# A change to a kernel

A Trainium2 kernel in raw Bass. Each change is traced through the code before it is run; then its result is given, and at the end why.

## The inputs

From the reference program:

~~~python
kernel_name = 'mk_xattn_ffn_d1_seqx_r2_1772a6'
~~~

The reference program's inputs, by name, type and shape:

~~~text
x: float32 [4, 2048, 512]
ctx_1024: float32 [4, 154, 512]
L0_xattn_Wq: float32 [1024, 512]
L0_xattn_Wk: float32 [512, 512]
L0_xattn_Wv: float32 [256, 512]
L0_xattn_Wo: float32 [512, 512]
L0_xattn_lam: float32 []
L0_xattn_g: float32 [512]
L0_ffn_ln1_g: float32 [512]
L0_ffn_ln1_b: float32 [512]
L0_ffn_w1: float32 [2048, 512]
L0_ffn_b1: float32 [2048]
L0_ffn_ln2_g: float32 [2048]
L0_ffn_ln2_b: float32 [2048]
L0_ffn_w2: float32 [512, 2048]
L0_ffn_b2: float32 [512]
~~~

## The kernel

This version passes the check below. Parts that the changes do not touch are left out, as marked.

~~~python
import math
from contextlib import ExitStack
import concourse.bass as bass
from concourse import mybir
F32 = mybir.dt.float32
F16 = mybir.dt.float16
ALU = mybir.AluOpType
ACT = mybir.ActivationFunctionType
AX = mybir.AxisListType
P = 128
D = 512
KD = D // P
BATCH, T, S = 4, 2048, 154
H, KV, DH = 16, 8, 32
HID = 2048
JH = HID // P
TB = 512
TT = TB // P
NBLK = BATCH * T // TB
BLK_PER_BATCH = T // TB
UNITS = 2 * H
KUNITS = 2 * KV
QM = UNITS * DH // P
# ... lines 24 to 29 left out
WSCALE = 256.0
ASCALE = 16.0
EPS = 1e-5
LAMBDA_INIT = 0.8 - 0.6 * math.exp(-0.3 * 12)
UPB = 3
TBLK = -(-UNITS // UPB)
NT = TT * TBLK
# ... lines 37 to 43 stand in the diff
    "q3 t30 t31 q4 ys r0 m0 yr q5 m1 q6 q7 yt m2 m3").split()]
MSHARE = [range(0, 8), range(8, 20), range(20, 32), range(32, NT)]
QLATE = 6
WCHUNK = 4
TFIRST = 1
TLAST = TFIRST + -(-NT // TSTEP) - 1
PAIR = 2 * UPT
QDMA = 3 * UPT * 16
def key_unit(slot):
    u = UPT * ORDER[slot // UPT] + slot % UPT
    return u // H * KV + (u % H) // (H // KV)
def maxima_beside(j):
    first = TSTEP * (j - TFIRST)
    return list(range(max(first, 0), max(min(first + TSTEP, NT), 0)))
def wait(eng, sem, c, per, k):
    if isinstance(c, int) and c * per + k <= 0:
        return
    eng.wait_ge(sem, c * per + k)
def build(nc, x, ctx, wq, wk, wv, wo, lam, g, ln1_g, ln1_b, w1, b1, ln2_g, ln2_b, w2, b2, out):
    x_blk = x.rearrange("b t d -> (b t) d").rearrange("(c s p) d -> c p s d", s=TT, p=P)
    out_blk = out.rearrange("b t d -> (b t) d").rearrange("(c s p) d -> c p s d", s=TT, p=P)
    k_store = nc.dram_tensor("k_store", (STKM, KUNITS, BATCH, SPAD), F16, kind="Internal").ap()
    v_store = nc.dram_tensor("v_store", (BATCH, P, KV * DH + QM // 2 * P), F32, kind="Internal").ap()
    VM = KV * DH
    with ExitStack() as es:
        def sb(name, shape, dt):
            return es.enter_context(nc.sbuf_tensor(name, shape, dt))
        def sem(name):
# ... lines 72 to 77 stand in the diff
        w1T, w2T = sb("w1T", [P, KD, HID], F16), sb("w2T", [P, JH, D], F16)
        ident, ident16 = sb("ident", [P, P], F32), sb("ident16", [P, P], F16)
        ones, ones_rest = sb("ones", [P, P], F32), sb("ones_rest", [P, P], F32)
        neghalf = sb("neghalf", [P, TT], F32)
# ... lines 82 to 88 left out
        wabs, wmean = sb("wabs", [P, 2, WCHUNK], F32), sb("wmean", [P, 2], F32)
        wtotal = sb("wtotal", [P, 2], F32)
        wscale, wstep = sb("wscale", [P, 2], F32), sb("wstep", [P, 2], F32)
        b1ln16 = sb("b1ln16", [P, KD, 2], F16)
        g2_row, out_const = sb("g2_row", [P, D], F32), sb("out_const", [P, D], F32)
        k_max, k_att = sb("k_max", [P, KUNITS, SPAD], F16), sb("k_att", [P, KUNITS, SPAD], F16)
        v_att = sb("v_att", [P, VM + QM // 2 * P], F32)
        stack_raw = sb("stack_raw", [P, UNITS * TB // 2], F32)
        stack = stack_raw[:].bitcast(F16).rearrange("p (u t) -> p u t", u=UNITS)
        ctxT = stack_raw[:, 0:KD * BATCH * S].rearrange("p (k b s) -> p k b s", k=KD, b=BATCH)
        o1 = KD * BATCH * S
# ... lines 100 to 106 stand in the diff
        w2n = arena[:, JH * D:2 * JH * D].rearrange("p (r h) -> p r h", r=KD)
        cut = [0]
        def part(words):
            cut[0] += words
            assert cut[0] <= 2 * HID * D // P
            return arena[:, cut[0] - words:cut[0]]
        x_in = part(TT * D).rearrange("p (s d) -> p s d", s=TT)
        q32 = part(2 * TB).rearrange("p (b t) -> p b t", b=2)
        xrows16 = part(KD * TB).bitcast(F16).rearrange("p (e k t) -> p e k t", e=2, k=KD)
        xhat = part(TT * D).rearrange("p (s d) -> p s d", s=TT)
        x_res = part(TT * D).rearrange("p (s d) -> p s d", s=TT)
        probs_words = 2 * 5 * TB
        probs_raw = part(probs_words)
        probs = probs_raw.rearrange("p (b n t) -> p b n t", b=2, n=5)
        gelu_t = probs_raw[:, 0:2 * TB].rearrange("p (b t) -> p b t", b=2)
        gsq_t = probs_raw[:, 2 * TB:4 * TB].rearrange("p (b t) -> p b t", b=2)
        gg16 = probs_raw[:, 4 * TB:7 * TB].bitcast(F16).rearrange("p (b e t) -> p b e t", b=3, e=2)
# ... lines 124 to 126 left out
        q16 = sb("q16", [P, 2, 2, TB], F16)
# ... lines 128 to 146 left out
        negmaxT = sb("negmaxT", [2 * UNITS, TB], F16)
        stats = sb("stats", [P, 2, TT, 6], F32)
        gate = sb("gate", [P, 1], F32)
        table = sb("table", [P, 2], F32)
        mv = sb("mv", [P, 2, TT, 2], F32)
        var = sb("var", [P, 4, TT], F32)
        rstd = sb("rstd", [P, 4, TT], F32)
# ... lines 154 to 156 left out
        s_ident0, s_ident, s_consts = sem("ident_zero"), sem("ident_ready"), sem("consts_ready")
        s_vec, s_vect, s_vecc = sem("vectors_loaded"), sem("vectors_transposed"), sem("vectors_copied")
        s_w = [sem(f"ffn_weights_loaded{n}") for n in range(2 * WCHUNK)]
        s_stage = [sem(f"stage_loaded{n}") for n in range(NSTG)]
        s_tile, s_tile_hi, s_tile_out = sem("tile_transposed"), sem("tile_hi"), sem("tile_out")
        s_gcol = sem("g_scaled")
        s_kv, s_k_hi, s_k_lo = sem("kv_product"), sem("k_hi"), sem("k_lo")
# ... lines 164 to 169 stand in the diff
        s_b1ln, s_l2, s_pick, s_lnrow, s_lncopy, s_spread, s_bias, s_rows = (sem(n) for n in (
            "b1ln_split", "ln2_split", "pick_ready", "ln2_product", "ln2_copied", "ln2_spread", "bias_ready", "rows_ready"))
        s_xin, s_xres, s_kmax, s_katt, s_vatt = (sem(n) for n in (
            "x_in_loaded", "x_res_loaded", "k_max_loaded", "k_att_loaded", "v_att_loaded"))
        s_st1, s_ag1, s_var1, s_rstd1, s_xhat1 = (sem(n) for n in (
            "ln1_stats", "ln1_aggr", "ln1_var", "ln1_rstd", "ln1_rows"))
        s_xt, s_xt_hi, s_xt_lo = sem("x_transposed"), sem("x_hi"), sem("x_lo")
        s_q, s_q_hi, s_q_lo = sem("q_product"), sem("q_hi"), sem("q_lo")
        s_pair_seen = sem("q_pair_seen")
        s_qst = [sem("even_pair_stacked"), sem("odd_pair_stacked")]
        s_t, s_tmax, s_nmhi, s_nmlo, s_nmt, s_nmc, s_nmst = (sem(n) for n in (
            "row_scores", "row_max", "negmax_hi", "negmax_lo", "negmax_transposed", "negmax_copied", "negmax_stacked"))
        s_s, s_p, s_pv, s_ol1, s_o2, s_ol2, s_inv, s_att = (sem(n) for n in (
            "scores", "probs", "values_done", "first_copied", "second_values_read", "second_read", "inverse_sum", "attn_ready"))
        s_q32, s_y, s_diff = sem("q_copied"), sem("ffn_out_read"), sem("attn_unscaled")
        s_att_hi, s_att_lo, s_sq, s_sqsum = sem("attn_hi"), sem("attn_lo"), sem("attn_square"), sem("attn_square_sum")
        s_rms, s_var2, s_rstd2, s_rsc = sem("rms_sum"), sem("rms_var"), sem("rms_rstd"), sem("rms_scaled")
        s_wo, s_mid, s_st2, s_ag2, s_var3, s_rstd3, s_xhat2 = (sem(n) for n in (
            "out_projected", "mid_ready", "ln2_stats", "ln2_aggr", "ln2_var", "ln2_rstd", "ln2_rows"))
        s_ht, s_ht_hi, s_ht_lo = sem("h_transposed"), sem("h_hi"), sem("h_lo")
        s_f1, s_gelu, s_gsq, s_gg_hi, s_gg_lo, s_acc = (sem(n) for n in (
            "hidden", "gelu", "gelu_square", "gelu_hi", "gelu_lo", "gelu_summed"))
        s_f2, s_sums, s_gln, s_rstd4, s_const, s_out, s_stored = (sem(n) for n in (
            "ffn_out", "gelu_sums", "gelu_ln_step", "gelu_rstd", "const_added", "out_ready", "out_stored"))
        s_gstep, s_gscaled, s_shift = sem("gelu_ln_small_step"), sem("gelu_ln_scaled"), sem("shift_added")
        tiles = [(ctx[b, r:r + n, :], n, "ctx", (b, r)) for b in range(BATCH) for r, n in ((0, P), (P, SR))]
        tiles += [(wk[r * P:(r + 1) * P, :], P, "wk", r) for r in range(D // P)]
        tiles += [(wv[r * P:(r + 1) * P, :], P, "wv", r) for r in range(VM // P)]
        tiles += [(wq[r * P:(r + 1) * P, :], P, "wq", r) for r in range(QM)]
        tiles += [(wo[r * P:(r + 1) * P, :], P, "wo", r) for r in range(KD)]
        N_KV_TILES = 2 * BATCH + D // P + VM // P
        KGRP = [(m, pair) for m in range(KUNITS * DH // P) for pair in range(BATCH // 2)]
# ... lines 202 to 218 stand in the diff
            r, q = divmod(n - JH, KD)
            return w2n[:, r, q * D:(q + 1) * D], 1
        block = es.enter_context(nc.Block())
        @block.sync
        def _(sp):
# ... lines 224 to 229 left out
            def setup():
                for n, (src, rows, _, _) in enumerate(tiles):
                    if n >= NSTG:
                        sp.wait_ge(s_tile, n - NSTG + 1)
                    sp.dma_start(stage[0:rows, n % NSTG, :], src).then_inc(s_stage[n % NSTG], 16)
                    if n == 3:
                        for at, (src, n_rows) in zip(vec_at, vec_src):
                            sp.dma_start(vec_rows[at:at + n_rows, :], src.rearrange("(k p) -> k p", p=P)).then_inc(s_vec, 16)
                        sp.dma_start(neglam[:], lam.rearrange("(a b) -> a b", a=1).broadcast_to([P, 1])).then_inc(s_vec, 16)
                        sp.dma_start(out_const[:], b2.rearrange("(a d) -> a d", a=1).broadcast_to([P, D])).then_inc(s_vec, 16)
                    c = n - WFIRST
                    if 0 <= c < WCHUNK:
                        sp.dma_start(w1n[:, c * JH // WCHUNK:(c + 1) * JH // WCHUNK, :], w1.rearrange(
                            "(c r p) d -> c p r d", p=P, c=WCHUNK)[c]).then_inc(s_w[c], 16)
                    elif WCHUNK <= c < 2 * WCHUNK:
                        r = c - WCHUNK
                        sp.dma_start(w2n[:, r, :], w2.rearrange("(r p) h -> r p h", p=P)[r]).then_inc(s_w[c], 16)
# ... lines 247 to 258 left out
                for half in range(2):
                    sp.wait_ge(s_kst[half], 16 * 3 * KUNITS // UPT // 2)
                    sp.wait_ge(s_vst[half], 16 * BATCH // 2)
# ... lines 262 to 267 left out
            def load_k_max(c, b):
                wait(sp, s_t, c, NT, 0)
                sp.dma_start(k_max[0:STKM], k_store[:, :, b, :]).then_inc(s_kmax, 16)
            def load_kv_att(c, b):
                wait(sp, s_pv, c, QM, 0)
# ... lines 273 to 277 left out
            def load_x_res(c):
                wait(sp, s_stored, c, 16 * TT, 0)
                sp.dma_start(x_res, x_blk[c]).then_inc(s_xres, 16)
            def stack_queries(c, p, before):
                wait(sp, s_q_lo, c, QM, 2 * p + 2)
                if before is not None:
                    sp.sem_inc(s_pair_seen, 1)
                    wait(sp, s_s, before, 2 * QM, 4 * p + 4)
# ... lines 286 to 295 left out
            def store(c):
                for tt in range(TT):
                    wait(sp, s_out, c, TT, tt + 1)
                    sp.dma_start(out_blk[c][:, tt, :], x_res[:, tt, :]).then_inc(s_stored, 16)
# ... lines 300 to 316 left out
            for p in range(QM // 2):
# ... lines 318 to 326 left out
        def _(pool):
            def setup():
                pool.memset(ident[:], 0.0).then_inc(s_ident0, 1)
                pool.wait_ge(s_ident0, 1)
                pool.affine_select(out=ident[:], in_=ident[:], compare_op=ALU.not_equal, fill=1.0, base=0,
# ... lines 332 to 340 stand in the diff
                pool.tensor_tensor(pair[:, n % 2, 1, :], q32[:, n % 2, :], pair[:, n % 2, 0, :],
                                   ALU.subtract).then_inc(s_q_lo, 1)
            def sum_squares(c, mp):
# ... lines 344 to 346 left out
                if mp == 1:
                    wait(pool, s_rms, c, 1, 0)
                    pool.tensor_tensor(sq_acc[:], attn_sq[:, 0, :], attn_sq[:, 1, :], ALU.add).then_inc(s_sqsum, 1)
                else:
                    wait(pool, s_sqsum, c, KD - 1, mp - 1)
                    pool.tensor_tensor(sq_acc[:], sq_acc[:], attn_sq[:, mp % 2, :], ALU.add).then_inc(s_sqsum, 1)
            def add_constant(c):
                wait(pool, s_xhat2, c, TT, TT)
                for tt in range(TT):
                    ins = pool.tensor_tensor(x_res[:, tt, :], x_res[:, tt, :], out_const[:], ALU.add)
                ins.then_inc(s_const, 1)
            def sum_gelu(c, j):
                wait(pool, s_gsq, c, JH, j + 1)
                if j == 1:
                    wait(pool, s_sums, c, 1, 0)
                    for e, src in ((0, gelu_t), (1, gsq_t)):
                        ins = pool.tensor_tensor(acc[:, e, :], src[:, 0, :], src[:, 1, :], ALU.add)
                else:
                    wait(pool, s_acc, c, JH - 1, j - 1)
                    for e, src in ((0, gelu_t), (1, gsq_t)):
                        ins = pool.tensor_tensor(acc[:, e, :], acc[:, e, :], src[:, j % 2, :], ALU.add)
                ins.then_inc(s_acc, 1)
            def iteration(i, ahead, ahead2):
                for what, n in STEPS:
                    if what == "q" and ahead:
                        q_lo(i + 1, n)
                    elif what == "a":
                        sum_squares(i, n)
                    elif what == "l" and n == 0 and ahead2:
                        power(0, s_var1, s_rstd1, i + 2)
# ... lines 377 to 383 stand in the diff
                add_constant(i)
                for j in range(1, JH):
                    sum_gelu(i, j)
                power(3, s_gln, s_rstd4, i)
# ... lines 388 to 394 left out
            for at, (what, n) in enumerate(PROLOGUE):
# ... lines 396 to 399 left out
                elif what == "xs":
# ... lines 401 to 411 left out
        def _(act):
            def setup():
                act.wait_ge(s_consts, 1)
                act.wait_ge(s_gcol, 1)
                for n, (_, rows, kind, at) in enumerate(tiles):
# ... lines 417 to 421 left out
                    elif kind in ("wk", "wv"):
                        dst = wkT if kind == "wk" else wvT
                        act.copy(dst[:, :, at * P:(at + 1) * P], bank).then_inc(s_tile_hi, 1)
                    elif kind == "wq":
                        act.mul(wqT_hi[:, :, at * P:(at + 1) * P], bank, WSCALE).then_inc(s_tile_hi, 1)
# ... lines 427 to 431 left out
                    for g in keys_beside(n):
# ... lines 433 to 435 left out
                            act.wait_ge(s_kst[m % 2], 16 * 3 * (m // 2))
                        if g == 0:
# ... lines 438 to 443 stand in the diff
                    act.copy(xrows16[:, 0, :, tt * P:(tt + 1) * P],
                             ps[:, tt, :].rearrange("p (k t) -> p k t", k=KD)).then_inc(s_xt_hi, 1)
            def q_hi(c, n):
                p = n // 2
                wait(act, s_q, c, QM, n + 1)
                if n >= 2:
                    wait(act, s_q_lo, c, QM, n - 1)
                if n % 2 == 0:
# ... lines 452 to 458 stand in the diff
                if gi % 2:
                    return
                wait(act, s_pv, c, QM, gi + 1)
                wait(act, s_ol2, c, KD, gi // 2)
                act.copy(o_first, ps[:, B_O, :])
                act.copy(l_first, ps[:, B_L, :]).then_inc(s_ol1, 1)
            def exponentials(c, gi):
                buf = gi % 2
                wait(act, s_s, c, 2 * QM, 2 * gi + 1)
                if gi >= 2:
                    wait(act, s_pv, c, QM, gi - 1)
                act.activation(probs[:, buf, 0:2, :], ps[:, 0:2, :], ACT.Exp).then_inc(s_p, 1)
                wait(act, s_s, c, 2 * QM, 2 * gi + 2)
                act.activation(probs[:, buf, 2:5, :], ps[:, 2:5, :], ACT.Exp).then_inc(s_p, 1)
            def attn_hi(c, mp):
                wait(act, s_att, c, KD, mp + 1)
                act.mul(attn16[:, 0, mp, :], attn[:, mp % 2, :], ASCALE).then_inc(s_att_hi, 1)
# ... lines 476 to 482 left out
            def h_hi(c, ahead):
                wait(act, s_ht, c, 1, 1)
                if ahead:
                    wait(act, s_qst[0], c + 1, QDMA * QM // 4, QDMA * QM // 4)
# ... lines 487 to 525 left out
            for what, n in PROLOGUE:
                if what == "t":
                    act.wait_ge(s_ternT, n + 1)
                    ternary_out(act.copy, n).then_inc(s_ternC, 1)
                elif what == "xt":
                    x_hi(0)
                elif what == "q":
                    if n == 0:
                        for half in range(2):
                            act.wait_ge(s_kst[half], 16 * 3 * KUNITS // UPT // 2)
# ... lines 536 to 544 left out
        def _(dve):
            def setup():
# ... lines 547 to 557 left out
                dve.tensor_scalar(pick[:, 1, :], pick[:, 0, :], -1.0, 1.0, ALU.mult, ALU.add).then_inc(s_pick, 1)
# ... lines 559 to 568 left out
                dve.tensor_scalar(neglam[:], neglam[:], -1.0, None, ALU.mult).then_inc(s_gcol, 1)
                for n, (_, rows, kind, at) in enumerate(tiles):
                    bank = ps[:, n % 4, :].rearrange("p (k r) -> p k r", k=KD)
                    if kind == "wq":
                        dve.wait_ge(s_tile_hi, n + 1)
                        cols = slice(at * P, (at + 1) * P)
                        dve.scalar_tensor_tensor(wqT_lo[:, :, cols], bank, WSCALE, wqT_hi[:, :, cols],
                                                 ALU.mult, ALU.subtract).then_inc(s_tile_out, 1)
                    elif kind == "wo":
                        dve.wait_ge(s_tile_hi, n + 1)
                        cols = slice(at * P, (at + 1) * P)
                        for k in range(KD):
                            ins = dve.scalar_tensor_tensor(woT_lo[:, k, cols], bank[:, k, :], g_col[:, k:k + 1],
                                                           woT_hi[:, k, cols], ALU.mult, ALU.subtract)
                        ins.then_inc(s_tile_out, 1)
                    for g in keys_beside(n):
                        m, pair = KGRP[g]
                        dve.wait_ge(s_k_hi, g + 1)
# ... lines 587 to 598 stand in the diff
                            dve.wait_ge(s_vst[b % 2], 16 * (b // 2))
                        bank = ps[:, 6 + b % 2, :]
                        dve.tensor_copy(v_new[:, b % 2, 0:VM], bank[:, 0:VM]).then_inc(s_vnew, 1)
                        for i in range(UPT):
                            rows = slice(DH * i, DH * i + SR)
                            src = bank[rows, VM:2 * VM].rearrange("p (m e d) -> p m e d", e=2, d=DH)[:, :, i // 2, :]
                            dst = v_new[rows, b % 2, VM:].rearrange("p (m e d) -> p m e d", e=UPT, d=DH)[:, :, i, :]
                            dve.tensor_copy(dst, src).then_inc(s_vnew, 1)
# ... lines 607 to 617 left out
                dve.tensor_reduce(wtotal[:], ps[:, 5, 0:2 * WCHUNK].rearrange("p (w c) -> p w c", w=2), AX.X,
                                  ALU.add).then_inc(s_scale, 1)
                dve.wait_ge(s_scale, 1)
                dve.tensor_scalar(wmean[:], wtotal[:], 1.0 / (HID * D), EPS, ALU.mult, ALU.max).then_inc(s_scale, 1)
# ... lines 622 to 625 left out
            def ternary(n):
                src, w = natural(n)
# ... lines 628 to 639 left out
            def ternary_vectors():
# ... lines 641 to 644 left out
                parts = bias_sums[:, 0, :].rearrange("p (j e) -> p j e", e=2)
                dve.wait_ge(s_bias, 2)
                dve.tensor_tensor(bias_sums[:, 1, 0:JH], parts[:, :, 0], parts[:, :, 1], ALU.add).then_inc(s_bias, 1)
                dve.wait_ge(s_bias, 3)
                dve.scalar_tensor_tensor(bias1, bias_sums[:, 1, 0:JH], wstep[:, 0:1], bias1, ALU.mult,
                                         ALU.add).then_inc(s_bias, 1)
                dve.wait_ge(s_spread, 1)
                dve.tensor_copy(g2_row[:], ps[:, 1, :]).then_inc(s_rows, 1)
                dve.scalar_tensor_tensor(out_const[:], ps[:, 2, :], wstep[:, 1:2], out_const[:], ALU.mult,
                                         ALU.add).then_inc(s_rows, 1)
            def ln1_stats(c):
# ... lines 656 to 665 left out
                dve.tensor_scalar(var[:, 0, :], mv[:, 0, :, 1], EPS, None, ALU.add).then_inc(s_var1, 1)
            def ln1_rows(c):
                wait(dve, s_rstd1, c, 1, 1)
                for tt in range(TT):
                    dve.tensor_scalar(x_in[:, tt, :], x_in[:, tt, :], mv[:, 0, tt, 0:1], rstd[:, 0, tt:tt + 1],
                                      ALU.subtract, ALU.mult).then_inc(s_xhat1, 1)
            def x_lo(c):
                for tt in range(TT):
                    wait(dve, s_xt_hi, c, TT, tt + 1)
                    cols = slice(tt * P, (tt + 1) * P)
                    dve.tensor_tensor(xrows16[:, 1, :, cols], ps[:, tt, :].rearrange("p (k t) -> p k t", k=KD),
                                      xrows16[:, 0, :, cols], ALU.subtract).then_inc(s_xt_lo, 1)
            def row_max(c, tb):
                b, tt = divmod(tb, TT)
                u0, u1 = UPB * b, min(UPB * b + UPB, UNITS)
                wait(dve, s_t, c, NT, tb + 1)
                dve.tensor_reduce(negmax[:, tt, u0:u1],
                                  ps[:, B_O + tb % 2, 0:(u1 - u0) * S].rearrange("p (u s) -> p u s", s=S),
                                  AX.X, ALU.max, negate=True).then_inc(s_tmax, 1)
            def split_maxima(c):
                wait(dve, s_tmax, c, NT, NT)
                wait(dve, s_nmt, c, 1, 0)
                dve.tensor_scalar(negmax16[:, :, 0, :], negmax[:], 1.0 / MSCALE, None, ALU.mult).then_inc(s_nmhi, 1)
                wait(dve, s_nmhi, c, 1, 1)
                dve.scalar_tensor_tensor(negmax16[:, :, 1, :], negmax[:], 1.0 / MSCALE, negmax16[:, :, 0, :],
                                         ALU.mult, ALU.subtract).then_inc(s_nmlo, 1)
            def copy_maxima(c):
                wait(dve, s_nmt, c, 1, 1)
                wait(dve, s_nmst, c, 32, 0)
                dve.tensor_copy(negmaxT[:], ps[0:2 * UNITS, B_O, 0:TB // 2].bitcast(F16)).then_inc(s_nmc, 1)
            def normalise(c, gi):
# ... lines 697 to 700 left out
                wait(dve, s_pv, c, QM, gi + 1)
                wait(dve, s_att, c, KD, mp)
                dve.tensor_tensor(cross_b, ps[:, B_O, :], l_first, ALU.mult).then_inc(s_o2, 1)
                dve.tensor_tensor(cross_a, ps[:, B_L, :], o_first, ALU.mult)
                dve.tensor_tensor(l_prod, ps[:, B_L, :], l_first, ALU.mult).then_inc(s_ol2, 1)
                wait(dve, s_ol2, c, KD, mp + 1)
                dve.scalar_tensor_tensor(cross_a, cross_b, neglam[:, 0:1], cross_a, ALU.mult, ALU.add).then_inc(s_diff, 1)
# ... lines 708 to 711 left out
                dve.tensor_tensor(attn[:, mp % 2, :], cross_a, l_prod, ALU.mult).then_inc(s_att, 1)
            def attn_lo(c, mp):
                wait(dve, s_att_hi, c, KD, mp + 1)
                dve.scalar_tensor_tensor(attn16[:, 1, mp, :], attn[:, mp % 2, :], ASCALE, attn16[:, 0, mp, :],
                                         ALU.mult, ALU.subtract).then_inc(s_att_lo, 1)
            def mid_rows(c):
                wait(dve, s_rms, c, 1, 1)
                dve.tensor_scalar(var[:, 1, :], ps[:, B_O, 0:TT], 1.0 / D, EPS, ALU.mult, ALU.add).then_inc(s_var2, 1)
                wait(dve, s_rstd2, c, 1, 1)
                dve.tensor_scalar(rms_scale[:], rstd[:, 1, :], (1.0 - LAMBDA_INIT) / (ASCALE * WSCALE), None,
# ... lines 722 to 744 stand in the diff
                for k in range(KD):
                    wait(dve, s_ht_hi, c, KD, k + 1)
                    dve.scalar_tensor_tensor(rows16[:, 1, k, :], ps[:, B_H + k, :], g1_col[:, k:k + 1],
                                             rows16[:, 0, k, :], ALU.mult, ALU.subtract).then_inc(s_ht_lo, 1)
            def gelu_lo(c, j):
                wait(dve, s_gg_hi, c, JH, j + 1)
                dve.scalar_tensor_tensor(gg16[:, j % 3, 1, :], gelu_t[:, j % 2, :], g2_col[:, j:j + 1],
                                         gg16[:, j % 3, 0, :], ALU.mult, ALU.subtract).then_inc(s_gg_lo, 1)
            def finish(c):
                G = 4
                wait(dve, s_sums, c, 1, 1)
                dve.tensor_scalar(mean_g[:], ps[:, B_H, 0:TT], 1.0 / HID, None, ALU.mult).then_inc(s_gstep, 1)
                wait(dve, s_gstep, c, G, 1)
                dve.tensor_tensor(meansq_g[:], mean_g[:], mean_g[:], ALU.mult).then_inc(s_gstep, 1)
                wait(dve, s_gstep, c, G, 2)
                dve.scalar_tensor_tensor(var_g[:], ps[:, B_H, TT:2 * TT], 1.0 / HID, meansq_g[:], ALU.mult,
                                         ALU.subtract).then_inc(s_gstep, 1)
                wait(dve, s_gstep, c, G, 3)
                dve.tensor_scalar(var[:, 3, :], var_g[:], EPS, None, ALU.add).then_inc(s_gln, 1)
                wait(dve, s_rstd4, c, 1, 1)
                dve.tensor_scalar(scale_g[:], rstd[:, 3, :], wstep[:, 1:2], None, ALU.mult).then_inc(s_gstep, 1)
                wait(dve, s_gstep, c, G, 4)
                dve.scalar_tensor_tensor(shift_g[:], mean_g[:], -1.0, scale_g[:], ALU.mult, ALU.mult).then_inc(s_gscaled, 1)
                wait(dve, s_const, c, 1, 1)
                wait(dve, s_f2, c, JH, JH)
                for tt in range(TT):
                    dve.scalar_tensor_tensor(x_res[:, tt, :], ps[:, tt, :], scale_g[:, tt:tt + 1], x_res[:, tt, :],
                                             ALU.mult, ALU.add).then_inc(s_y, 1)
                wait(dve, s_gscaled, c, 1, 1)
                for tt in range(TT):
                    wait(dve, s_y, c, TT, tt + 1)
                    dve.scalar_tensor_tensor(x_res[:, tt, :], g2_row[:], shift_g[:, tt:tt + 1], x_res[:, tt, :],
                                             ALU.mult, ALU.add).then_inc(s_out, 1)
# ... lines 778 to 824 left out
        def _(pe):
            def setup():
# ... lines 827 to 829 left out
                for n, (_, rows, kind, at) in enumerate(tiles):
                    pe.wait_ge(s_stage[n % NSTG], 16 * (n // NSTG + 1))
# ... lines 832 to 840 left out
                    for g in keys_beside(n):
                        m, pair = KGRP[g]
                        if g == 0:
                            pe.wait_ge(s_tile_hi, T_WQ - VM // P)
# ... lines 845 to 851 left out
                    for b in values_beside(n):
                        if b == 0:
                            pe.wait_ge(s_tile_hi, T_WQ)
# ... lines 855 to 859 left out
                        for i in range(UPT):
                            for k in range(KD):
# ... lines 862 to 868 stand in the diff
                pe.wait_ge(s_consts, 1)
                pe.wait_ge(s_vnew, 5 * BATCH)
                pe.wait_ge(s_tile_hi, len(tiles))
# ... lines 872 to 881 stand in the diff
                pe.wait_ge(s_ternC, NTERN)
                pe.wait_ge(s_xt_lo, TT)
# ... lines 884 to 899 left out
            def split_product(dst, w_hi, w_lo, r_hi, r_lo, first, last):
                pe.matmul(dst, w_hi, r_hi, start=first, stop=False)
                pe.matmul(dst, w_hi, r_lo, start=False, stop=False)
                return pe.matmul(dst, w_lo, r_hi, start=False, stop=last)
# ... lines 904 to 908 left out
                        ins = pe.transpose(ps[:, tt, k * P:(k + 1) * P], x_in[:, tt, k * P:(k + 1) * P], ident[:])
                    ins.then_inc(s_xt, 1)
# ... lines 911 to 920 stand in the diff
                b, tt = divmod(tb, TT)
                u0, u1 = UPB * b, min(UPB * b + UPB, UNITS)
# ... lines 923 to 925 left out
                if tt == 0 and (b == 0 or p > (u0 - 1) // PAIR):
                    wait(pe, s_qst[p % 2], c, QDMA * QM // 4, QDMA * (p // 2 + 1))
                if tb >= 2:
                    wait(pe, s_tmax, c, NT, tb - 1)
# ... lines 930 to 939 left out
            def scores(c, gi):
                if gi == 0:
                    wait(pe, s_nmst, c, 32, 32)
                    wait(pe, s_katt, c, 16, 16)
                else:
                    wait(pe, s_p, c, 2 * QM, 2 * gi)
                for i in range(UPT):
                    u = UPT * gi + i
                    if gi == 0 and not (isinstance(c, int) and c == 0):
# ... lines 949 to 952 left out
                for i in range(UPT):
                    u = UPT * gi + i
# ... lines 955 to 961 stand in the diff
                    wait(pe, s_vatt, c, 16, 16)
                elif gi % 2:
                    wait(pe, s_ol1, c, KD, gi // 2 + 1)
                else:
                    wait(pe, s_o2, c, KD, gi // 2)
                for i in range(UPT):
                    kv = (UPT * m + i) // (H // KV)
                    pe.matmul(ps[DH * i:DH * i + DH, B_O, :], v_att[:, kv * DH:(kv + 1) * DH], probs[:, buf, i, :],
                              start=True, stop=False)
# ... lines 971 to 976 stand in the diff
            def rms_sums(c):
                wait(pe, s_sqsum, c, KD - 1, KD - 1)
# ... lines 979 to 982 left out
            def out_projection(c, tt, pairs):
                wait(pe, s_att_lo, c, KD, pairs[-1] + 1)
                cols = slice(tt * P, (tt + 1) * P)
                for k in pairs:
                    ins = split_product(ps[:, tt, :], attn16[:, 0, k, cols], attn16[:, 1, k, cols], woT_hi[:, k, :],
# ... lines 988 to 990 left out
            def h_transposes(c, ahead):
                if ahead:
                    wait(pe, s_q32, c + 1, QM, QM)
# ... lines 994 to 1024 left out
            def iteration(i, ahead, ahead2):
                for what, n in STEPS:
                    if what == "q" and ahead:
                        queries(i + 1, n)
# ... lines 1029 to 1035 stand in the diff
                out_projection(i, 1, (3,))
                rms_sums(i)
                out_projection(i, 2, (3,))
# ... lines 1039 to 1044 stand in the diff
                    wait(pe, s_mid, i, TT, TT)
                    x_transposes(i + 2)
                for j in range(JH):
                    beside = maxima_beside(j) if ahead else []
# ... lines 1049 to 1055 left out
                    if ahead and j == TLAST + 1:
# ... lines 1057 to 1061 left out
            for what, n in PROLOGUE:
                if what == "t":
                    ternary(n)
                elif what == "xt":
                    x_transposes(0)
# ... lines 1067 to 1076 stand in the diff
                    pe.wait_ge(s_bias, 4)
                    pe.wait_ge(s_rows, 2)
                    x_transposes(1)
# ... lines 1080 to 1104 left out
~~~

## The check

Each version is built for the chip and then run in the instruction-level simulator with its race detector on. The run must end, and the outputs must be finite and agree with the reference within bounds. A version can fail by a data race, a semaphore race, a deadlock, NaN or inf, wrong values, a read of memory that it has not written, or a refusal by the build. The simulator fills memory that was never written with NaN and refuses most reads of bytes that still belong to an earlier tile. The race detector takes semaphore waits and drains, with what follows from them, as order. Queue order serves between TensorE's matmuls and transposes, except in the row-tile case below; on another engine it does not order a compute instruction's write after an earlier compute instruction's read, whatever the distance. It also counts as data races, when nothing orders them, two engines on one PSUM bank and 32-partition quadrant, reads included; two matmuls from different row tiles of one tiling mode into one bank and quadrant; and two Pool instructions in which different Q7 cores both read or both write the same 16 partitions, the cores being counted from each operand's start partition. A wait on an engine's compute instruction covers its earlier compute instructions. Most reads of SBUF or PSUM bytes last written under another tensor's name are refused, padding included.

## Change 1, to the kernel above

~~~diff
--- before.py
+++ after.py
@@ -37,7 +37,7 @@
 TSTEP = 4
 ORDER = [m for p in range(QM // 2) for m in (p, p + QM // 2)]
 STEPS = [(w[0], int(w[1])) for w in (
-    "q0 s0 q1 s1 v0 s2 v1 s3 v2 q2 a0 s4 v3 l0 s5 v4 q3 l1 a1 s6 v5 q4 s7 v6 q5 a2 v7 a3").split()]
+    "q0 q1 s0 q2 s1 v0 s2 v1 s3 v2 a0 s4 v3 l0 s5 v4 q3 l1 a1 s6 v5 q4 s7 v6 q5 a2 v7 a3").split()]
 WFIRST = 13
 PROLOGUE = [(w.rstrip("0123456789"), int(w.lstrip("tqmrxys") or 0)) for w in (
     " ".join(f"t{n}" for n in range(18)) + " xs t18 t19 xr t20 t21 xt t22 t23 q0 t24 t25 q1 t26 t27 q2 t28 t29 "
@@ -72,6 +72,8 @@
             return es.enter_context(nc.semaphore(name))
         ps = es.enter_context(nc.psum_tensor("ps", [P, 8, 512], F32))
         B_SREST, B_Q, B_O, B_L = 4, 5, 6, 7
+        def query_bank(n):
+            return B_L if n in (1, QM - 1) else B_Q
         B_H = 4
         wqT_hi, wqT_lo = sb("wqT_hi", [P, KD, 2 * H * DH], F16), sb("wqT_lo", [P, KD, 2 * H * DH], F16)
         woT_hi, woT_lo = sb("woT_hi", [P, KD, D], F16), sb("woT_lo", [P, KD, D], F16)
@@ -100,7 +102,7 @@
         wkT = stack_raw[:, o1:o1 + KD * D].rearrange("p (k n) -> p k n", k=KD)
         wvT = stack_raw[:, o1 + KD * D:o1 + KD * (D + VM)].rearrange("p (k n) -> p k n", k=KD)
         o2 = o1 + KD * (D + VM)
-        NSTG = 4
+        NSTG = 5
         stage = stack_raw[:, o2:o2 + NSTG * D].rearrange("p (n d) -> p n d", n=NSTG)
         arena = sb("arena", [P, 2 * HID * D // P], F32)
         w1n = arena[:, 0:JH * D].rearrange("p (r d) -> p r d", r=JH)
@@ -164,6 +166,7 @@
         s_kst, s_vst = [sem("k_stored0"), sem("k_stored1")], [sem("v_stored0"), sem("v_stored1")]
         s_krst, s_vnew = sem("key_rows_stored"), sem("v_new")
         s_krows, s_v0 = sem("key_rows"), sem("v_cleared")
+        s_aabs = sem("abs_summed_by_scalar")
         s_abs, s_abssum, s_scale = sem("abs_summed"), sem("abs_total"), sem("scale_step")
         s_sign, s_ternT, s_ternC = sem("sign_ready"), sem("ternary_transposed"), sem("ternary_copied")
         s_tern = [sem("even_ternary_ready"), sem("odd_ternary_ready")]
@@ -202,17 +205,19 @@
         NTERN = 2 * JH
         NVEC = len(vec_src) + 2
         T_WQ, T_WO = N_KV_TILES, N_KV_TILES + QM
-        TERN_BANK = (4, 6, 7)
+        TERN_BANK = (4, 6)
         def keys_beside(n):
             return [g for g in range(len(KGRP)) if T_WQ + g // 2 == n]
         def values_beside(n):
             return [b for b in range(BATCH) if T_WQ + len(KGRP) // 2 + b == n]
         def ternary_out(copy, n):
-            src = ps[:, TERN_BANK[n % 3], 0:TB // 2].bitcast(F16).rearrange("p (k r) -> p k r", k=KD)
+            src = ps[:, TERN_BANK[n % 2], 0:TB // 2].bitcast(F16).rearrange("p (k r) -> p k r", k=KD)
             if n < JH:
                 return copy(w1T[:, :, n * P:(n + 1) * P], src)
             r, q = divmod(n - JH, KD)
             return copy(w2T[:, KD * q:KD * q + KD, r * P:(r + 1) * P], src)
+        def ffn_piece(g):
+            return arena[:, g * JH * D // WCHUNK:(g + 1) * JH * D // WCHUNK]
         def natural(n):
             if n < JH:
                 return w1n[:, n, :], 0
@@ -332,9 +337,11 @@
                                    pattern=[[-1, P]], channel_multiplier=1).then_inc(s_ident, 1)
                 pool.memset(neghalf[:], -0.5).then_inc(s_ident, 1)
                 pool.wait_ge(s_ident, 2)
-            def power(slot, ready, done, c):
-                wait(pool, ready, c, 1, 1)
-                pool.tensor_tensor(rstd[:, slot, :], var[:, slot, :], neghalf[:], ALU.pow).then_inc(done, 1)
+            def power(slot, ready, done, c, parts=1):
+                for n in range(parts):
+                    cols = slice(n * TT // parts, (n + 1) * TT // parts)
+                    wait(pool, ready, c, parts, n + 1)
+                    pool.tensor_tensor(rstd[:, slot, cols], var[:, slot, cols], neghalf[:, cols], ALU.pow).then_inc(done, 1)
             def q_lo(c, n):
                 wait(pool, s_q_hi, c, QM, n + 1)
                 pair = q_pair[n // 2 % 2]
@@ -377,7 +384,7 @@
                 power(1, s_var2, s_rstd2, i)
                 if ahead:
                     q_lo(i + 1, QLATE)
-                power(2, s_var3, s_rstd3, i)
+                power(2, s_var3, s_rstd3, i, 2)
                 if ahead:
                     for n in range(QLATE + 1, QM):
                         q_lo(i + 1, n)
@@ -438,6 +445,13 @@
                             act.wait_ge(s_v0, 1)
                         src = ps[:, 4 + g % 2, 0:2 * S].rearrange("p (b s) -> p b s", b=2)
                         act.copy(k16[:, m % 2, 0, 2 * pair:2 * pair + 2, 0:S], src).then_inc(s_k_hi, 1)
+                    if T_WQ <= n < T_WO and n % 2 == 0:
+                        g = n - T_WQ
+                        act.wait_ge(s_w[g], 16)
+                        if g:
+                            act.wait_ge(s_aabs, g // 2)
+                        act.activation(q16[:].rearrange("p a b t -> p (a b t)"), ffn_piece(g), ACT.Abs,
+                                       accum_out=wabs[:, g // WCHUNK, g % WCHUNK:g % WCHUNK + 1]).then_inc(s_aabs, 1)
             def x_hi(c):
                 for tt in range(TT):
                     wait(act, s_xt, c, TT, tt + 1)
@@ -452,7 +466,7 @@
                     wait(act, s_qst[p % 2], c, QDMA * QM // 4, QDMA * (p // 2))
                 if n == 0:
                     wait(act, s_f1, c - 1, JH, 0)
-                act.mul(q32[:, n % 2, :], ps[:, B_Q, :], 1.0 / WSCALE).then_inc(s_q32, 1)
+                act.mul(q32[:, n % 2, :], ps[:, query_bank(n), :], 1.0 / WSCALE).then_inc(s_q32, 1)
                 wait(act, s_q32, c, QM, n + 1)
                 act.copy(q_pair[p % 2][:, n % 2, 0, :], q32[:, n % 2, :]).then_inc(s_q_hi, 1)
             def copy_first(c, gi):
@@ -587,12 +601,11 @@
                         src = ps[:, 4 + g % 2, 0:2 * S].rearrange("p (b s) -> p b s", b=2)
                         dve.tensor_tensor(k16[:, m % 2, 1, 2 * pair:2 * pair + 2, 0:S], src,
                                           k16[:, m % 2, 0, 2 * pair:2 * pair + 2, 0:S], ALU.subtract).then_inc(s_k_lo, 1)
-                    if T_WQ <= n < T_WO:
+                    if T_WQ <= n < T_WO and n % 2:
                         g = n - T_WQ
                         dve.wait_ge(s_w[g], 16)
-                        src = w1n[:, g * JH // WCHUNK:(g + 1) * JH // WCHUNK, :] if g < WCHUNK else w2n[:, g - WCHUNK, :]
-                        dve.tensor_reduce(wabs[:, g // WCHUNK, g % WCHUNK:g % WCHUNK + 1], src,
-                                          AX.XY if g < WCHUNK else AX.X, ALU.add, apply_absolute_value=True).then_inc(s_abs, 1)
+                        dve.tensor_reduce(wabs[:, g // WCHUNK, g % WCHUNK:g % WCHUNK + 1], ffn_piece(g), AX.X, ALU.add,
+                                          apply_absolute_value=True).then_inc(s_abs, 1)
                     for b in values_beside(n):
                         dve.wait_ge(s_kv, len(KGRP) + b + 1)
                         if b >= 2:
@@ -722,23 +735,30 @@
                                   ALU.mult).then_inc(s_rsc, 1)
                 wait(dve, s_rsc, c, 1, 1)
                 wait(dve, s_xres, c, 16, 16)
-                for tt in range(TT + 1):
-                    if tt < TT:
+                def mid(half):
+                    for tt in (2 * half, 2 * half + 1):
                         wait(dve, s_wo, c, TT, tt + 1)
                         dve.scalar_tensor_tensor(x_res[:, tt, :], ps[:, tt, :], rms_scale[:, tt:tt + 1],
                                                  x_res[:, tt, :], ALU.mult, ALU.add).then_inc(s_mid, 1)
-                    if tt > 0:
-                        wait(dve, s_mid, c, TT, tt)
-                        dve.bn_stats(stats[:, 1, tt - 1, :], x_res[:, tt - 1, :]).then_inc(s_st2, 1)
-                wait(dve, s_st2, c, TT, TT)
-                dve.memset(gate[:], 0.0)
-                for tt in range(TT):
-                    ins = dve.bn_aggr(mv[:, 1, tt, :], stats[:, 1, tt, :])
-                ins.then_inc(s_ag2, 1)
-                wait(dve, s_ag2, c, 1, 1)
-                dve.tensor_scalar(var[:, 2, :], mv[:, 1, :, 1], 1.0 + EPS, EPS * EPS, ALU.mult, ALU.add).then_inc(s_var3, 1)
-                wait(dve, s_rstd3, c, 1, 1)
-                for tt in range(TT):
+                def variances(half):
+                    tts = slice(2 * half, 2 * half + 2)
+                    for tt in (2 * half, 2 * half + 1):
+                        wait(dve, s_mid, c, TT, tt + 1)
+                        dve.bn_stats(stats[:, 1, tt, :], x_res[:, tt, :]).then_inc(s_st2, 1)
+                    wait(dve, s_st2, c, TT, 2 * half + 2)
+                    dve.memset(gate[:], 0.0)
+                    for tt in (2 * half, 2 * half + 1):
+                        ins = dve.bn_aggr(mv[:, 1, tt, :], stats[:, 1, tt, :])
+                    ins.then_inc(s_ag2, 1)
+                    wait(dve, s_ag2, c, 2, half + 1)
+                    dve.tensor_scalar(var[:, 2, tts], mv[:, 1, tts, 1], 1.0 + EPS, EPS * EPS, ALU.mult,
+                                      ALU.add).then_inc(s_var3, 1)
+                mid(0)
+                variances(0)
+                mid(1)
+                variances(1)
+                for tt in range(TT):
+                    wait(dve, s_rstd3, c, 2, tt // 2 + 1)
                     dve.tensor_scalar(xhat[:, tt, :], x_res[:, tt, :], mv[:, 1, tt, 0:1], rstd[:, 2, tt:tt + 1],
                                       ALU.subtract, ALU.mult).then_inc(s_xhat2, 1)
             def h_lo(c):
@@ -862,7 +882,8 @@
                                 ins = pe.matmul(bank[DH * i:DH * i + SR, VM:2 * VM], ctxT[:, k, b, P:S], wvT[:, k, :],
                                                 start=(k == 0), stop=(k == KD - 1))
                         ins.then_inc(s_kv, 1)
-                pe.wait_ge(s_abs, 2 * WCHUNK)
+                pe.wait_ge(s_abs, WCHUNK)
+                pe.wait_ge(s_aabs, WCHUNK)
                 pe.wait_ge(s_k_lo, len(KGRP))
                 pe.matmul(ps[:, 5, 0:2 * WCHUNK], ones[:], wabs[:].rearrange("p w c -> p (w c)"), start=True,
                           stop=True).then_inc(s_abssum, 1)
@@ -872,10 +893,10 @@
                 pe.wait_ge(s_tile_out, sum(t[2] in ("wq", "wo") for t in tiles))
             def ternary(n):
                 pe.wait_ge(s_tern[n % 2], n // 2 + 1)
-                if n >= 3:
-                    pe.wait_ge(s_ternC, n - 2)
+                if n >= 2:
+                    pe.wait_ge(s_ternC, n - 1)
                 for k in range(KD):
-                    ins = pe.transpose(ps[:, TERN_BANK[n % 3], 0:TB // 2].bitcast(F16)[:, k * P:(k + 1) * P],
+                    ins = pe.transpose(ps[:, TERN_BANK[n % 2], 0:TB // 2].bitcast(F16)[:, k * P:(k + 1) * P],
                                        tern[:, n % 4, k * P:(k + 1) * P], ident16[:])
                 ins.then_inc(s_ternT, 1)
             def ternary_vectors():
@@ -911,10 +932,13 @@
             def queries(c, n):
                 m = ORDER[n]
                 wait(pe, s_xt_lo, c, TT, TT)
-                wait(pe, s_q32, c, QM, n)
+                if n == 1:
+                    wait(pe, s_tmax, c, NT, 0)
+                elif n < QM - 1:
+                    wait(pe, s_q32, c, QM, {0: -1, 2: 1}.get(n, n))
                 for k in range(KD):
                     cols = slice(m * P, (m + 1) * P)
-                    ins = split_product(ps[:, B_Q, :], wqT_hi[:, k, cols], wqT_lo[:, k, cols], xrows16[:, 0, k, :],
+                    ins = split_product(ps[:, query_bank(n), :], wqT_hi[:, k, cols], wqT_lo[:, k, cols], xrows16[:, 0, k, :],
                                         xrows16[:, 1, k, :], k == 0, k == KD - 1)
                 ins.then_inc(s_q, 1)
             def row_scores(c, tb):
@@ -955,7 +979,7 @@
                     ins = pe.matmul(ps[DH * i:DH * i + DH, B_SREST, :], k_att[0:STKM, key_unit(u), P:SPAD],
                                     stack[0:STKM, u, :], start=True, stop=True)
                 ins.then_inc(s_s, 1)
-            def values(c, gi):
+            def values(c, gi, ahead):
                 m, buf = ORDER[gi] % (QM // 2), gi % 2
                 wait(pe, s_p, c, 2 * QM, 2 * gi + 2)
                 if gi == 0:
@@ -971,6 +995,8 @@
                 pe.matmul(ps[:, B_O, :], v_att[:, VM + m * P:VM + (m + 1) * P], probs[:, buf, 4, :], start=False, stop=True)
                 if gi % 2 == 0 and gi > 0:
                     wait(pe, s_ol2, c, KD, gi // 2)
+                if gi == 0 and ahead:
+                    wait(pe, s_q32, c + 1, QM, 2)
                 for i in range(UPT):
                     pe.matmul(ps[DH * i:DH * i + DH, B_L, :], ones[:, 0:DH], probs[:, buf, i, :], start=True, stop=False)
                 pe.matmul(ps[:, B_L, :], ones_rest[:], probs[:, buf, 4, :], start=False, stop=True).then_inc(s_pv, 1)
@@ -1029,7 +1055,7 @@
                     elif what == "s":
                         scores(i, n)
                     elif what == "v":
-                        values(i, n)
+                        values(i, n, ahead)
                 for tt in range(TT):
                     out_projection(i, tt, (0, 1, 2))
                 out_projection(i, 0, (3,))
@@ -1039,6 +1065,8 @@
                 out_projection(i, 3, (3,))
                 if ahead:
                     for n in range(QLATE, QM):
+                        if n == QM - 1:
+                            wait(pe, s_ol2, i, KD, KD)
                         queries(i + 1, n)
                 h_transposes(i, ahead)
                 if ahead2:
@@ -1067,10 +1095,14 @@
                 elif what == "q":
                     if n == 0:
                         pe.wait_ge(s_scale, 1)
+                    if n == QM - 1:
+                        pe.wait_ge(s_tmax, MSHARE[1][-1] + 1)
                     queries(0, n)
                 elif what == "r":
                     ternary_vectors()
                 elif what == "m":
+                    if n == 2:
+                        pe.wait_ge(s_q32, QM)
                     for tb in MSHARE[n]:
                         row_scores(0, tb)
                 elif what == "yt":
~~~

### Trace

1. Hunks in order.
 - STEPS: q1 goes before s0, and q2 goes between s0 and s1.
 - query_bank: n=1 and n=7 use bank 7 (B_L), the others bank 5.
 - NSTG 4→5: stage slots in stack_raw and the s_stage semaphores.
 - New semaphore s_aabs. TERN_BANK loses bank 7. ffn_piece is a flat view of arena.
 - Pool `power` gets parts; slot 2 runs in two.
 - ACT takes the even weight pieces (Abs, accumulator into wabs, elements into q16).
 - ACT q_hi reads query_bank.
 - DVE reduces the odd pieces only. The mid stage runs in halves (s_st2, s_ag2, s_var3, s_rstd3).
 - PE: waits on s_abs and s_aabs, ternary waits, queries waits, values waits, q7 waits, prologue waits.

2. Space of the fifth stage slot. o1 = 4·4·154 = 2464 words; wkT adds 2048 and wvT 1024, so o2 = 5536. 5·512 = 2560 ends at 8096; stack_raw holds 32·256 = 8192. It fits. Slot reuse: load n waits `s_tile >= n-4`, so tile n-5 has been transposed. PE waits `s_stage[n % NSTG]` at 16·(n//NSTG+1): tile 5 uses slot 0 and value 32. Short ctx tiles write only their rows; the PE read extent is in left-out lines.

3. Weight sums. T_WQ=14 and T_WO=22, so g runs 0..7. ACT takes 0,2,4,6 and DVE 1,3,5,7, each producer giving 4 increments. `pe.wait_ge(s_abs, WCHUNK)` and `pe.wait_ge(s_aabs, WCHUNK)` want 4 and 4. A piece is 16·512/4 = 2048 words and eight make 16384, the arena size. Piece 0 is w1n rows 0..3, piece 4 is w2n row 0; each matches the DMA counted by s_w[g]. All eight wabs columns are written.

4. ACT's scratch. q16 has 2·2·512 = 2048 elements, equal to the piece. Do its four writes race? g=2,4,6 wait s_aabs 1,2,3, each the preceding write. The last write precedes q_hi: PE waits s_aabs 4, sums, DVE raises s_scale, PE waits for it before q0, and ACT waits s_q. That chain closes it. Whether q16 has another setup alias is in left-out lines. The Trainium skill's ScalarE activation tables page says the accumulator adds fp32 results, so the fp16 elementwise output does not narrow the sum. wabs is F32.

5. Can ACT block setup? At n=20 it needs s_w[6], issued by SP at n=19 after `s_tile >= 15`. Tiles up to 14 do not depend on ACT's step 20. No cycle.

6. Ternary on banks 4 and 6. Transpose n waits s_ternC n-1, meaning copies 0..n-2 are done: t2 waits 1 and t31 waits 30. ACT performs every copy in order. Prologue cycle test: t26 needs copy 24, which ACT does after q_hi 0; that needs PE q0, already issued. t27 needs copy 25, before ACT's q_hi 1. It advances.

7. Prologue q1 on bank 7. The earlier users are the value products, closed by `pe.wait_ge(s_vnew, 5 * BATCH)`. Its s_tmax wait is 0 and is skipped. q2 waits s_q32 ≥ 1 (q0 read from bank 5), q3 waits 3, which also covers q1's read of bank 7 before m0 writes there. q6 waits 6.

8. Prologue q7. m0 and m1 fill banks 6 and 7 with tb 0..19; the wait is `MSHARE[1][-1] + 1` = 20, all read. m2 then waits s_q32 ≥ 8, so ACT's read of q7 precedes tb 21 in bank 7. ACT's q_hi 6 and 7 need q_lo and pair 1 stacked, neither needing m2. The order holds.

9. Iteration i, q0 and q1. For i=0, q0 of block 1 waits s_q32 ≥ 7, which is q6, the last bank-5 query. The end of the previous block passed h_transposes' full wait when it was ahead. q1 waits s_tmax ≥ 44·(i+1): the maxima of block i, made in the prologue or in iteration i-1. Reachable, and bank 7 is free.

10. Values 0 writes B_L after q1. `wait(pe, s_q32, c + 1, QM, 2)` needs 8(i+1)+2, and ACT does q_hi 0 and 1 before exponentials 0 if it walks STEPS (its loop is left out). q2 needs +1, and ACT's q_hi 2 needs q_lo 1. No cycle among PE, ACT and Pool.

11. Does moving q1 ahead of s0 lose order on q32[:,1], read by Pool q_lo 7 of block i? ACT waits s_q from PE. PE had passed the row-scores wait on s_qst for pair 3 of block i, whose DMA followed s_q_lo for both members. That path orders Pool's read first. q32[:,0] is rewritten at n=2 after q_lo 0.

12. Iteration q7. Bank 7 was last read by DVE normalise; `wait(pe, s_ol2, i, KD, KD)` covers cross_a's read too, being earlier on DVE. ACT's last first-copy was waited by values 7 through s_ol1. h_transposes then waits s_q32 for all 8 before using banks 4..7.

13. Halved statistics. s_mid and s_st2 stay at 4 per block, with s_st2 waited at 2 and 4. s_ag2, s_var3 and s_rstd3 give 2 per block, and the printed waits use per=2. Pool part 0 waits 2c+1 on columns 0:2 and part 1 waits 2c+2 on 2:4. xhat tt=0,1 wait 2c+1; tt=2,3 wait 2c+2. The two gate memsets are separated by the s_ag2 wait, whose increment follows the first memset. Shapes [P,2] agree on all operands.

14. Pool sits at q_lo 6 before power(2). q6 needs s_q32 5 reads past and no LN2 result, and q7 needs s_ol2, already due. DVE waits for s_rstd3 only after both var halves are issued. It completes.

15. Weighing. No printed line gives a fault. The riskiest access is values 0 writing bank 7 after q1, closed by the s_q32 +2 wait; next is q16 as scratch, closed by the s_aabs and s_scale chain as far as printed. The remaining risk lies in left-out lines: aliases of q16 and other waiters on s_abs or s_rstd3. The forecast is a pass.

Verdict before the run: it passes the check (chance of passing: 82 in 100).

### Result

The version passed the check.

## Why change 1 passed

A near version failed with a data race:

~~~text
PsumBankConflict: PSUM bank conflict (core 0): PE WRITE(ps) and the earlier Activation READ(ps) both use PSUM bank 7, partitions 0-31, and nothing orders them: the earlier instruction is Activation instruction #78 and engine PE is only synchronized with Activation instructions through #77.
Prior Instruction I-1254 : ACT TensorCopy wait:S[ternary_transposed]>=24 out=[dt.float16@w2T_set+6272:[[8192, 128], [512, 4], [1, 128]]] in=[dt.float16@ps_set+7168:[[8192, 128], [1, 512]]]  update:S[ternary_copied]++1
[cut]
~~~

From that version to this one:

~~~diff
--- before.py
+++ after.py
@@ -206,5 +206,5 @@
         NVEC = len(vec_src) + 2
         T_WQ, T_WO = N_KV_TILES, N_KV_TILES + QM
-        TERN_BANK = (4, 6, 7)
+        TERN_BANK = (4, 6)
         def keys_beside(n):
             return [g for g in range(len(KGRP)) if T_WQ + g // 2 == n]
@@ -212,5 +212,5 @@
             return [b for b in range(BATCH) if T_WQ + len(KGRP) // 2 + b == n]
         def ternary_out(copy, n):
-            src = ps[:, TERN_BANK[n % 3], 0:TB // 2].bitcast(F16).rearrange("p (k r) -> p k r", k=KD)
+            src = ps[:, TERN_BANK[n % 2], 0:TB // 2].bitcast(F16).rearrange("p (k r) -> p k r", k=KD)
             if n < JH:
                 return copy(w1T[:, :, n * P:(n + 1) * P], src)
@@ -894,8 +894,8 @@
             def ternary(n):
                 pe.wait_ge(s_tern[n % 2], n // 2 + 1)
-                if n >= 3:
-                    pe.wait_ge(s_ternC, n - 2)
+                if n >= 2:
+                    pe.wait_ge(s_ternC, n - 1)
                 for k in range(KD):
-                    ins = pe.transpose(ps[:, TERN_BANK[n % 3], 0:TB // 2].bitcast(F16)[:, k * P:(k + 1) * P],
+                    ins = pe.transpose(ps[:, TERN_BANK[n % 2], 0:TB // 2].bitcast(F16)[:, k * P:(k + 1) * P],
                                        tern[:, n % 4, k * P:(k + 1) * P], ident16[:])
                 ins.then_inc(s_ternT, 1)
~~~

The place most open to failure is prologue query 1, which now writes PSUM bank 7 while ternary work is still interleaved: `t22 t23 q0 t24 t25 q1`. `TERN_BANK = (4, 6)` keeps it right, because no ternary copy reads bank 7. The bank's earlier value products are closed by `pe.wait_ge(s_vnew, 5 * BATCH)`.

The near version kept `(4, 6, 7)` with `n % 3`. Piece 23 gives 23 % 3 = 2, bank 7. Its copy is the message's I-1254: it waits for `ternary_transposed` 24, its fp16 offset 7168 is 3584 words = 7·512, and w2T offset 6272 = 12·512 + 128 fits r=1, q=3. PE's newest ternary wait before query 1 was at t25, `s_ternC` >= 23, which covers copies 0 to 22. Copy 23 was unordered: PE knew Activation only through #77, and the copy is #78. The cut message does not show the writer, but the printed code leaves only query 1: t26 first waits for `s_ternC` >= 24, which covers copy 23, and between t23 and that wait q0 writes bank 5, t24 bank 4 and t25 bank 6.

In the passing kernel before the change, queries used bank 5, and the first row scores on bank 7 came after `pe.wait_ge(s_ternC, NTERN)`.

The rule is in the message and in the Trainium skill's PSUM page: two engines on one bank and quadrant must be ordered, because accesses that meet there raise an error on the chip and may return wrong data. The near version on a chip: not run.

The trace in hindsight. The forecast was right. Steps 6 and 7 decided it: ternary on banks 4 and 6, and bank 7 free for query 1 after the value products. Step 7 never named the ternary copies as the users removed from bank 7, so the near fault was closed without being posed.

Step 14 is false in "q6 needs s_q32 5 reads past": `.get(n, n)` gives 6, so the wait is 8(i+1)+6, and step 7 had 6. Step 10's "ACT's q_hi 2 needs q_lo 1" holds only as the count `s_q_lo` 1 within the block: the call that must have finished is q_lo 0, as step 11 has it.

Left-out lines carried part of step 2 (extent of the PE read), step 4 (aliases of q16), step 10 (ACT's loop), and step 11 (the stacking DMAs). The pass settles those doubts, and the one on other waiters of s_abs or s_rstd3, for the simulator only.

To carry over. When a product moves to another PSUM bank inside an interleaved prologue, list every rotation that also uses that bank, and count whether the writer's latest wait covers the last read there. A wait sized for the rotation's own reuse can stop one copy short for a newcomer.
